# A change to a kernel

A Trainium2 kernel in raw Bass for eight cores. Each change is traced through the code before it is run; then its result is given, and at the end why.

## The inputs

From the reference program:

~~~python
kernel_name = 'mk_decoder_preln_d1_seqx_r4_006ba0'
~~~

The reference program's inputs, by name, type and shape, before any split over the cores:

~~~text
x: float32 [32, 128, 512]
ctx_512: float32 [32, 128, 128]
L0_attn_W_in: float32 [512, 1536]
L0_attn_b_in: float32 [1536]
L0_attn_W_out: float32 [512, 512]
L0_attn_b_out: float32 [512]
L0_attn_gamma: float32 [512]
L0_attn_beta: float32 [512]
L0_ffn_W_r: float32 [8, 512]
L0_ffn_b_r: float32 [8]
L0_ffn_W1: float32 [2048, 512]
L0_ffn_b1: float32 [2048]
L0_ffn_W2: float32 [512, 2048]
L0_ffn_b2: float32 [512]
L0_ffn_A1: float32 [8, 8, 512]
L0_ffn_B1: float32 [8, 2048, 8]
L0_ffn_A2: float32 [8, 8, 2048]
L0_ffn_B2: float32 [8, 512, 8]
~~~

## The kernel

This version passes the check below. Parts that the changes do not touch are left out, as marked.

~~~python
from contextlib import ExitStack
import numpy as np
import concourse.bass as bass
from concourse import mybir
F32 = mybir.dt.float32
F16 = mybir.dt.float16
ALU = mybir.AluOpType
ACT = mybir.ActivationFunctionType
AX = mybir.AxisListType
NCORES = 8
P = 128
BATCH, S, D = 32, 128, 512
ROWS = BATCH // NCORES
GB = 2
NG = ROWS // GB
T = GB * S
KC = D // P
F = 2048
FC = F // P
NH, KVH, DH = 32, 8, 16
HPG = NH // KVH
PAIRS = NH // 2
SLOT = 64
# ... lines 24 to 28 left out
SCORE_SCALE = DH ** -0.5
# ... lines 30 to 36 left out
SM = 2.0 ** 6
SH = 2.0 ** 4
RING = 4
# ... lines 40 to 42 left out
    def __init__(self, sem, per_group, by=1):
        self.sem, self.per_group, self.by = sem, per_group, by
    def count(self, g, k=None):
        k = self.per_group if k is None else k
        return g * (self.per_group * self.by) + k * self.by
class Chain:
    def __init__(self, eng, sig):
        self.eng, self.sig, self.g, self.n = eng, sig, 0, 0
# ... lines 51 to 55 left out
    def link(self, instruction):
        self.step(instruction)
        self.eng.wait_ge(self.sig.sem, self.sig.count(self.g, self.n))
    def end(self):
        assert self.n == self.sig.per_group, (self.sig.sem, self.n)
def build(nc, x_d, keys_d, ctx_d, kconst_d, w_in_d, cols_d, b_kv_d, w_out_d, b_out_d,
          a1r_d, b_r_d, w1t_d, w2t_d, b2_d, b1t_d, a2t_d, b2t_d, rope_d, kd_d, out_d):
    ctx = ExitStack()
    with ctx:
        def sb(name, shape, dt=F32):
            return ctx.enter_context(nc.sbuf_tensor(name, shape, dt))
        def sem(name):
            return ctx.enter_context(nc.semaphore(name))
        def sig(name, per_group, by=1):
            return Signal(sem(name), per_group, by)
        region_a = sb("w_in_and_w_out_then_w2", [P, 2 * FC * D], F16)
# ... lines 72 to 75 left out
        w1 = sb("w1", [P, 2, KC, F], F16)
        a1r = sb("a1r", [P, KC, 2, U1W], F16)
        a2 = sb("a2", [P, FC, 2, ER], F16)
        lb1h = sb("lb1h", [P, F], F16)
        lb1l = sb("lb1l", [ER, F], F16)
        lb2h = sb("lb2h", [P, D], F16)
        lb2l = sb("lb2l", [ER, D], F16)
# ... lines 83 to 91 left out
        idf = sb("idf", [P, P])
        idb = sb("idb", [P, P], F16)
# ... lines 94 to 97 left out
        ones16 = sb("ones16", [P, 1], F16)
# ... lines 99 to 109 left out
        junk = [t[:, 1, 0:D // 2].bitcast(F16) for t in xn1]
        def halves(flat):
            return flat.bitcast(F16).rearrange("p (a k t) -> p a k t", a=2, k=KC)
        xnT0 = sb("xnT0_then_h3T", [P, 2 * KC * T], F16)
# ... lines 114 to 119 left out
        EX = sb("EX", [P, 2, HPG * P])
        prs = [t.bitcast(F16).rearrange("p (b h n) -> p b h n", b=GB, h=2)
# ... lines 122 to 129 left out
        qas0 = sb("qas0", [P, 2, KC, T], F16)
# ... lines 131 to 134 left out
        t2s = ffn_scratch[:, 512:1024].bitcast(F16).rearrange("p (s a t) -> p s a t", s=2, a=2)
        HS = ffn_scratch[:, 1024:1536].rearrange("p (s t) -> p s t", s=2)
        def pairs(flat):
            return flat.bitcast(F16).rearrange("p (q t) -> p q t", t=P)
        QxT = [[pairs(KV0[:, 0, :, :].rearrange("p h n -> p (h n)")), pairs(t)]
               for t in (ffn_scratch[:, 0:1024], part_b(6))]
        ex = [EX[:, 0, :], EX[:, 1, :], *(Q2[:, i, :] for i in range(2))]
        exh, exl = ([t[:, i * HPG * P:(i + 1) * HPG * P] for t in ts for i in range(2)]
                    for ts in ((qas0[:, 0].rearrange("p k t -> p (k t)"), KV0[:, 1, 0, :].bitcast(F16)),
                               (qas0[:, 1].rearrange("p k t -> p (k t)"), ffn_scratch[:, 1024:1536].bitcast(F16))))
        keys = part_b(6)[:, 0:ROWS * S].rearrange("p (r t) -> p r t", r=ROWS)
        khl = part_b(6)[:, ROWS * S:].bitcast(F16).rearrange("p (a r t) -> p a r t", a=2, r=ROWS)
        kx = sb("kx", [P, GB, KVH, 2, P], F16)
        vst = sb("vst", [P, GB, P])
# ... lines 149 to 155 stand in the diff
        rt = sb("rt", [P, GB, U1W])
        lg = sb("lg", [P, GB, NE])
        top = sb("top", [P, 5, GB])
        sel = sb("sel", [P, 8, GB, NE])
        sume = sb("sume", [P, GB])
        rho = sb("rho", [P, GB])
        w1st = sb("w1st", [P, GB])
        rho1 = sb("rho1", [P, GB])
# ... lines 164 to 166 left out
        zz = routing[:, 2 * GB * ER:4 * GB * ER].bitcast(F16).rearrange("p (b k h e) -> p b k h e", b=GB, k=2, h=2)
        drho = routing[:, 4 * GB * ER:4 * GB * ER + GB * P].rearrange("p (b n) -> p b n", b=GB)
        zT = sb("zT", [P, 2, T], F16)
        rhoB = sb("rhoB", [P, T])
        hs = sb("hs", [P, 2, FC, T], F16)
        u2, us, z2f, z2g = (T2[:, i // 2, (i % 2) * GB * ER:(i % 2 + 1) * GB * ER].rearrange("p (b e) -> p b e", b=GB)
                            for i in range(4))
        z2s = sin[:, 0:GB * ER].bitcast(F16).rearrange("p (b h e) -> p b h e", b=GB, h=2)
        z2T = cos[:, 0:GB * P // 2].bitcast(F16).rearrange("p (b t) -> p b t", b=GB)
# ... lines 176 to 182 left out
        banks = [ctx.enter_context(nc.psum_tensor(f"bank{i}", [P, 512], F32)) for i in range(8)]
        FB, UB, AB = banks[0:2], banks[2], banks[3:8]
        YL = AB[0:2]
        HB = [[FB[0], AB[3], AB[4], FB[1]] + [(third, FB[0], FB[1])[(c - 4) % 3] for c in range(4, FC)] for third in (AB[0], AB[2])]
        UBv = UB[:, :].rearrange("p (b h e) -> p b h e", b=4, h=2)
        TURN_B = [[FB[0], FB[1]], [FB[0], FB[1]]]
        KV_B = [[[AB[3], AB[4]], [UB, AB[0]]], [[FB[0], FB[1]], [UB, AB[0]]]]
        Q_B = [[AB[1], AB[2]], [FB[0], FB[1]]]
        A_B = [AB[3], UB]
        Y_B = [[AB[4], AB[3]], [FB[0], FB[1]]]
# ... lines 193 to 234 left out
        qa_hi = sig("qa_high", GB)
        qa_lo = sig("qa_low", GB)
        y_ps = sig("y_in_psum", GB)
        x1_rdy = sig("x1_ready", GB)
        stats2 = sig("stats2_ready", GB)
        norm2 = sig("norm2_ready", GB)
        q2_rdy = sig("q_normed", GB)
        qx_hi = sig("qx_high", GB)
# ... lines 243 to 254 stand in the diff
        ex_hi_v = sig("exp_high_by_vector", KVH * GB // 2)
        ex_lo_v = sig("exp_low_by_vector", KVH * GB // 2)
        ex_lo_p = sig("exp_low_by_pool", KVH * GB // 2)
        pv_done = sig("pv_done", KVH * GB)
        on_rdy = sig("attention_normed", 2 * GB)
        x2_rdy = sig("x2_ready", 2 * GB)
        stats3 = sig("stats3_ready", GB)
        norm3 = sig("norm3_ready", GB)
# ... lines 263 to 268 left out
        rho_rdy = sig("rho_ready", 2 * GB)
        zz_rdy = sig("z_parts_ready", 1)
        zT_ps = sig("zT_in_psum", 1)
        zT_rdy = sig("zT_ready", 1)
        drho_rdy = sig("rho_diagonal_ready", GB)
        rho_ps = sig("rho_rows_in_psum", 1)
        rhoB_rdy = sig("rho_rows_ready", 1)
        dve_s1 = sig("vector_step_stats1", GB)
# ... lines 277 to 283 stand in the diff
        pool_x = sig("pool_step_x", 2 * GB)
        f1_ps = sig("hidden1_in_psum", FC)
        h1_rdy = sig("hidden1_ready", FC)
        f2_ps = sig("hidden2_in_psum", FC)
        h2_rdy = sig("hidden2_ready", FC)
        t2_rdy = sig("weighted2_ready", FC)
        t2_hi = sig("weighted2_high", FC)
        t2_lo = sig("weighted2_low", FC)
# ... lines 292 to 322 left out
        W_OUT = 2 * KC
        BEFORE_W2 = n_pieces - KC
        POOL_PIECES = [W_OUT + 4, W_OUT + 5]
        slot_of = [0, 1, 2, 3, 5, 6, 7, 8, 4, 9, 10, 11, 4, 13, 12, 13, 12, 14, 15, 4, 14]
        def staged(i, rows=P):
            shape = pieces[i][1]
            place, first, _ = stages[slot_of[i]]
            v = places[place][0:rows, first:first + int(np.prod(shape))]
# ... lines 331 to 345 left out
        def _(sp):
            def load_piece(i):
                if i >= BEFORE_W2:
                    sp.wait_ge(x1_rdy.sem, x1_rdy.count(NG - 1))
                if split_before(i):
                    wait_split(sp, split_before(i))
                for (r0, r1), src in pieces[i][0]:
                    sp.dma_start(staged(i)[r0:r1], src).then_inc(s_stage[slot_of[i]], 16)
            def spread_keys(g):
                for a in range(2):
                    for i, part in enumerate((0, 0, 1)):
# ... lines 357 to 362 stand in the diff
                load_piece(i)
                if i == 1:
                    sp.dma_start(X[:, 1, :, :], x_d[GB:2 * GB].rearrange("b s d -> s b d")).then_inc(x_in[1], 16)
            sp.dma_start(bkv[:, :], b_kv_d.partition_broadcast(P)).then_inc(s_bkv, 16)
            for i in range(KC, W_OUT):
                load_piece(i)
            sp.dma_start(rope[:, :, :], rope_d).then_inc(s_rope, 16)
            load_piece(W_OUT)
            sp.dma_start(keys[:, :, :], keys_d.rearrange("b n t -> n b t")).then_inc(s_kc, 16)
            sp.dma_start(bout[:, :], b_out_d.partition_broadcast(P)).then_inc(s_rows, 16)
            sp.dma_start(b2b[:, :], b2_d.partition_broadcast(P)).then_inc(s_rows, 16)
            sp.dma_start(brb[:, :], b_r_d.partition_broadcast(P)).then_inc(s_rows, 16)
            for i in range(W_OUT + 1, W_OUT + 6):
                load_piece(i)
            sp.wait_ge(s_khi, 1)
            sp.wait_ge(s_klo, 1)
            sp.dma_start(kd_d.rearrange("a b n t -> n a b t"), khl[:, :, :, :]).then_inc(s_kd, 16)
            sp.dma_start(vst[:, :, :], ctx_d[0:GB].rearrange("b t n -> t b n")).then_inc(v_in.sem, 16)
            sp.wait_ge(s_pconst, N_PCONST)
            for a in range(2):
                at = a * SLOT + 3 * DH
# ... lines 384 to 397 stand in the diff
                    sp.dma_start(out_d[g * GB + b], OUT[:, b, :]).then_inc(out_st.sem, 16)
            sp.wait_ge(out_st.sem, out_st.count(NG - 1))
        @block.gpsimd
        def _(pool):
            for i, v in enumerate((EPS, -0.5, -1.0, SA)):
                pool.memset(small[:, i, :], v).then_inc(s_pconst, 1)
            pool.memset(idf[:, :], 0.0).then_inc(s_pconst, 1)
            pool.memset(idb[:, :], 0.0).then_inc(s_pconst, 1)
            pool.wait_ge(s_pconst, N_PCONST - 4)
            for m in (idf, idb):
# ... lines 408 to 410 left out
            n1, l1, xc, turned = Chain(pool, pool_n1), Chain(pool, pool_l1), Chain(pool, pool_x), Chain(pool, pool_rot)
            def rsqrt(chain, dst, src, scratch):
                n = src.shape[-1]
                chain.link(pool.tensor_tensor(scratch, src, small[:, 0, 0:n], ALU.add))
                return pool.tensor_tensor(dst, scratch, small[:, 1, 0:n], ALU.pow)
            def low_weights(i, part=0, parts=1):
                low = pieces[i][3]
                rows, n = low.shape[0], pieces[i][1][0] // parts
                cs = slice(part * n, (part + 1) * n)
                pool.wait_ge(s_hi, i + 1)
                made = pool.tensor_tensor(low[:, cs], staged(i, rows)[:, cs], pieces[i][2][0:rows, cs], ALU.subtract)
                if part == parts - 1:
                    made.then_inc(s_lo_p, 1)
            def norm_scales(g):
# ... lines 425 to 428 left out
                n1.link(pool.tensor_tensor(n[:, 7, :], var, small[:, 0, :], ALU.add))
                n1.link(pool.tensor_tensor(n[:, 2, :], n[:, 7, :], small[:, 0, :], ALU.mult))
                n1.link(pool.tensor_tensor(n[:, 3, :], n[:, 2, :], var, ALU.add))
                pool.tensor_tensor(n[:, 4, :], n[:, 3, :], small[:, 1, :], ALU.pow).then_inc(norm1.sem, 1)
                n1.link(pool.tensor_tensor(n[:, 0, :], n[:, 7, :], small[:, 1, :], ALU.pow))
                n1.link(pool.tensor_tensor(n[:, 1, :], n[:, 0, :], mean, ALU.mult))
# ... lines 435 to 440 left out
            def rotate_parts(g, b):
# ... lines 442 to 445 left out
                turned.link(pool.tensor_tensor(by_cos, kv, cos.unsqueeze(1).to_broadcast([P, 2, ROT]), ALU.mult))
                for o in range(2):
                    turned.link(pool.tensor_tensor(by_sin[:, :, o::2], KV[g][:, b, :, 1 - o:ROT:2],
# ... lines 449 to 457 left out
            def token_weights(g, b):
                w = wn[:, g, b:b + 1]
                pool.wait_ge(norms.sem, norms.count(g, 2 * (b + 1)))
                l1.link(pool.tensor_tensor(w, ss[:, g, b, 0:1], ss[:, g, b, 1:2], ALU.mult))
                l1.link(pool.tensor_tensor(w, w, small[:, 1, 0:1], ALU.pow))
                pool.tensor_tensor(w, w, small[:, 3, 0:1], ALU.mult).then_inc(wn_rdy.sem, 1)
            def query_norm(g, b):
                pool.wait_ge(stats2.sem, stats2.count(g, b + 1))
                rsqrt(xc, nrm[:, g, 8, b:b + 1], mv[:, g, 1, b, 1:2], nrm[:, g, 7, b:b + 1]).then_inc(norm2.sem, 1)
            def low_exp(g, b, u):
# ... lines 468 to 472 left out
                pool.tensor_tensor(exl[i], ex[i], exh[i], ALU.subtract).then_inc(ex_lo_p.sem, 1)
            def ffn_norm(g, b):
                pool.wait_ge(stats3.sem, stats3.count(g, b + 1))
                rsqrt(xc, nrm[:, g, 9, b:b + 1], mv[:, g, 2, b, 1:2], nrm[:, g, 10, b:b + 1]).then_inc(norm3.sem, 1)
            def low_weighted(g, c):
# ... lines 478 to 481 left out
                pool.tensor_tensor(t2s[:, s, 1, :], T2[:, s, :], t2s[:, s, 0, :], ALU.subtract).then_inc(t2_lo.sem, 1)
# ... lines 483 to 485 left out
            pool.memset(Qx[0], 0.0).then_inc(s_pconst, 1)
# ... lines 487 to 497 left out
            xc.begin(0)
            l1.begin(1)
            query_norm(0, 0)
            low_weights(W_OUT + 4, 0, 4)
            query_norm(0, 1)
            for part in (1, 2):
                low_weights(W_OUT + 4, part, 4)
# ... lines 505 to 507 left out
            low_weights(W_OUT + 4, 3, 4)
            low_weights(W_OUT + 5)
            wait_split(pool, W_OUT + 5)
# ... lines 511 to 521 left out
            xc.end()
            xc.begin(1)
# ... lines 524 to 532 left out
            xc.end()
# ... lines 534 to 536 left out
        def _(act):
# ... lines 538 to 582 left out
            def high_values(g, b):
                act.wait_ge(v_in.sem, v_in.count(g))
                if g:
                    act.wait_ge(pv_done.sem, pv_done.count(g - 1, KVH * (b + 1)))
                act.activation(vx[:, b, :, 0:DH], vst[:, b, :].rearrange("p (g e) -> p g e", g=KVH), ACT.Copy, scale=SQ).then_inc(v_hi.sem, 1)
            def high_query(g, b):
                act.wait_ge(q2_rdy.sem, q2_rdy.count(g, b + 1))
                if g:
                    act.wait_ge(qxT_ps.sem, qxT_ps.count(0))
# ... lines 592 to 599 stand in the diff
                n = KVH * b + u
                act.wait_ge(st_ps.sem, st_ps.count(g, n + 1))
                if n >= RING:
                    low = ex_lo_v if n % 2 else ex_lo_p
                    act.wait_ge(low.sem, low.count(g, (n - RING) // 2 + 1))
                act.activation(ex[n % RING], AB[1 + u % 2][:, :], ACT.Exp, scale=SCORE_SCALE / (SQ * SQ), bias=lnsa[:, :]).then_inc(ex_rdy.sem, 1)
            def high_exp(g, b, u):
                n = KVH * b + u
                act.wait_ge(ex_rdy.sem, ex_rdy.count(g, n + 1))
# ... lines 609 to 611 left out
            def high_h3(g, b):
                act.wait_ge(h3T_ps.sem, h3T_ps.count(g, b + 1))
                act.activation(h3T[:, 0, :, b * S:(b + 1) * S], AB[b][:, :].rearrange("p (k t) -> p k t", k=KC), ACT.Copy, scale=SX).then_inc(h3_hi.sem, 1)
# ... lines 615 to 640 left out
            for i in range(KC, W_OUT):
                high_weights(i)
            scale_xn(1, 0)
            wait_split(act, W_OUT)
# ... lines 645 to 649 left out
            high_weights(W_OUT)
            kv_norms(0, 1)
            high_keys()
            make_base(0)
            scale_q(0, 0)
            high_product(0, 1)
            for i in range(W_OUT + 1, W_OUT + 4):
                high_weights(i)
            scale_q(0, 1)
            scale_weights(W_OUT + 4)
            act.wait_ge(s_pconst, N_PCONST)
# ... lines 661 to 681 stand in the diff
                if n % 2:
                    high_exp(0, *divmod(n - 1, KVH))
                if n == 0:
                    high_product(1, 1)
                if n == 1:
                    scale_q(1, 0)
                if n == 5:
                    high_weights(W_OUT + 8)
# ... lines 690 to 693 left out
            router_exps(0)
            high_weights(BEFORE_W2)
            for c in range(FC + 2):
                if c < FC:
                    gelu(0, c, H1, f1_ps, h1_rdy, hs_rdy)
                if c < GB:
                    high_query(1, c)
                if c >= 2:
# ... lines 702 to 710 stand in the diff
                    high_weights(BEFORE_W2 + 1 + W2_HIGH.index(c))
            for n in range(GB * KVH):
                exps(1, *divmod(n, KVH))
                if n % 2:
                    high_exp(1, *divmod(n - 1, KVH))
            high_h3(1, 0)
            high_h3(1, 1)
            router_exps(1)
# ... lines 719 to 728 left out
        def _(dve):
            dve.memset(ones[:, :], 1.0).then_inc(s_const, 1)
            dve.memset(vx[:, :, :, DH:DH + 1], SQ).then_inc(s_const, 1)
# ... lines 732 to 736 left out
            l1, xc, ff, turned = Chain(dve, dve_l1), Chain(dve, dve_x), Chain(dve, dve_ff), Chain(dve, dve_rot)
            def low_weights(i, part=0, parts=1):
                loads, shape, hi, lo, scale = pieces[i]
                rows, n = lo.shape[0], shape[0] // parts
                cs = slice(part * n, (part + 1) * n)
                dve.wait_ge(s_hi, i + 1)
                low = dve.scalar_tensor_tensor(lo[:, cs], staged(i, rows)[:, cs], scale, hi[0:rows, cs], ALU.mult, ALU.subtract)
                if part == parts - 1:
                    low.then_inc(s_lo, 1)
            def low_keys():
                dve.wait_ge(s_khi, 1)
                dve.scalar_tensor_tensor(khl[:, 1], keys[:, :, :], SQ, khl[:, 0], ALU.mult, ALU.subtract).then_inc(s_klo, 1)
            def stats(chain, g, norm, b, sig_):
                chain.link(dve.bn_stats(stat[:, g, b, :], X[:, g, b, :]))
# ... lines 751 to 756 left out
            def norm_x(g):
                dve.wait_ge(norm1.sem, norm1.count(g))
                for b in range(GB):
                    dve.tensor_scalar(xn1[g][:, b, :], X[:, g, b, :], mv[:, g, 0, b, 0:1], nrm[:, g, 4, b:b + 1], ALU.subtract, ALU.mult).then_inc(xn_rdy.sem, 1)
            def low_xn(g, b):
                dve.wait_ge(xn_hi.sem, xn_hi.count(g, b + 1))
                bs = slice(b * S, (b + 1) * S)
                dve.scalar_tensor_tensor(xnT[g][:, 1, :, bs], xn1[g][:, b, :].rearrange("p (k t) -> p k t", k=KC), SX, xnT[g][:, 0, :, bs], ALU.mult, ALU.subtract).then_inc(xn_lo.sem, 1)
# ... lines 765 to 784 left out
            def low_product(g, b):
                dve.wait_ge(pr_hi.sem, pr_hi.count(g, b + 1))
                dve.scalar_tensor_tensor(prs[g][:, b, 1, :], KV[g][:, b, 0, :], wn[:, g, b:b + 1], prs[g][:, b, 0, :], ALU.mult, ALU.subtract).then_inc(pr_lo.sem, 1)
            def make_a(g, b):
                dve.wait_ge(a_ps.sem, a_ps.count(g, b + 1))
                l1.link(dve.tensor_scalar(asum[:, g, b, :], A_B[g][:, b * KC:(b + 1) * KC],
                                          (1.0 - IDENTITY_WEIGHT) / SA, IDENTITY_WEIGHT, ALU.mult, ALU.add))
                l1.link(dve.tensor_scalar(acol[:, g, b, :], asum[:, g, b, :], SQ / (SX * SW), None, ALU.mult))
                dve.scalar_tensor_tensor(bqa[:, g, b, :], asum[:, g, b, :], SQ, bq, ALU.mult, ALU.mult).then_inc(a_rdy.sem, 1)
            def split_qa(g, b):
# ... lines 795 to 798 left out
                dve.tensor_tensor(qas[g][:, 1, :, bs], QA[g][:, b], qas[g][:, 0, :, bs], ALU.subtract).then_inc(qa_lo.sem, 1)
# ... lines 800 to 806 left out
            def make_query(g, b):
                dve.wait_ge(norm2.sem, norm2.count(g, b + 1))
                dve.tensor_scalar(Q2[:, b, :], X[:, g, b, :], mv[:, g, 1, b, 0:1], nrm[:, g, 8, b:b + 1], ALU.subtract, ALU.mult).then_inc(q2_rdy.sem, 1)
            def low_values(g, b):
                dve.wait_ge(v_hi.sem, v_hi.count(g, b + 1))
                dve.scalar_tensor_tensor(vx[:, b, :, DH + 1:], vst[:, b, :].rearrange("p (g e) -> p g e", g=KVH), SQ,
                                         vx[:, b, :, 0:DH], ALU.mult, ALU.subtract).then_inc(v_lo.sem, 1)
            def low_query(g, b):
# ... lines 815 to 836 stand in the diff
                if n >= RING:
                    dve.wait_ge(pv_done.sem, pv_done.count(g, n - RING + 1))
                i = n % RING
                dve.tensor_copy(exh[i], ex[i]).then_inc(ex_hi_v.sem, 1)
                dve.wait_ge(ex_hi_v.sem, ex_hi_v.count(g, n // 2 + 1))
                dve.tensor_tensor(exl[i], ex[i], exh[i], ALU.subtract).then_inc(ex_lo_v.sem, 1)
            def divide_values(g, b, h):
                dve.wait_ge(pv_done.sem, pv_done.count(g, KVH * b + HPG * (h + 1)))
                acc = AB[3 + h][:, 0:NH // 2 * (DH + 1)].rearrange("p (h e) -> p h e", e=DH + 1)
                xc.link(dve.reciprocal(rl[:, h, :].unsqueeze(2), acc[:, :, DH:DH + 1]))
                dve.tensor_tensor(ON[:, h, :].rearrange("p (h e) -> p h e", e=DH), acc[:, :, 0:DH],
                                  rl[:, h, :].unsqueeze(2).to_broadcast([P, NH // 2, DH]), ALU.mult).then_inc(on_rdy.sem, 1)
# ... lines 849 to 852 left out
            def stats_x2(g, b):
                dve.wait_ge(x2_rdy.sem, x2_rdy.count(g, 2 * (b + 1)))
                stats(xc, g, 2, b, stats3)
            def make_h3(g, b):
                dve.wait_ge(norm3.sem, norm3.count(g, b + 1))
                dve.tensor_scalar(XN[:, b, :], X[:, g, b, :], mv[:, g, 2, b, 0:1], nrm[:, g, 9, b:b + 1], ALU.subtract, ALU.mult).then_inc(h3_rdy.sem, 1)
            def low_h3(g, b):
                dve.wait_ge(h3_hi.sem, h3_hi.count(g, b + 1))
                bs = slice(b * S, (b + 1) * S)
                dve.scalar_tensor_tensor(h3T[:, 1, :, bs], AB[b][:, :].rearrange("p (k t) -> p k t", k=KC), SX, h3T[:, 0, :, bs], ALU.mult, ALU.subtract).then_inc(h3_lo.sem, 1)
            def spread(v):
                return v.unsqueeze(2).to_broadcast([P, GB, NE])
            def first_of(logits, top_, mask):
                xc.link(dve.tensor_tensor(sel[:, 0], logits, spread(top_), ALU.is_equal))
                xc.link(dve.tensor_tensor(sel[:, 1], sel[:, 0], descend[:, :].unsqueeze(1).to_broadcast([P, GB, NE]), ALU.mult))
                xc.link(dve.tensor_reduce(top[:, 3, :].unsqueeze(2), sel[:, 1], AX.X, ALU.max))
                xc.link(dve.tensor_tensor(mask, sel[:, 1], spread(top[:, 3, :]), ALU.is_equal))
            def read_router(g, b):
                dve.wait_ge(u1_ps.sem, u1_ps.count(g, b + 1))
                xc.link(dve.tensor_reduce(rt[:, b, :].unsqueeze(2), AB[0][:, b * 2 * U1W:(b + 1) * 2 * U1W].rearrange("p (h w) -> p w h", h=2), AX.X, ALU.add))
            def rank(g):
                xc.link(dve.scalar_tensor_tensor(lg[:, :, :], rt[:, :, ER:U1W], 1.0 / (SX * SW), brb[:, :].unsqueeze(1).to_broadcast([P, GB, NE]), ALU.mult, ALU.add))
                xc.step(dve.tensor_reduce(top[:, 1, :].unsqueeze(2), lg[:, :, :], AX.X, ALU.max, negate=True))
                xc.link(dve.tensor_reduce(top[:, 0, :].unsqueeze(2), lg[:, :, :], AX.X, ALU.max))
                first_of(lg[:, :, :], top[:, 0, :], sel[:, 2])
                xc.link(dve.scalar_tensor_tensor(sel[:, 3], sel[:, 2], -HUGE, lg[:, :, :], ALU.mult, ALU.add))
                dve.tensor_reduce(top[:, 2, :].unsqueeze(2), sel[:, 3], AX.X, ALU.max).then_inc(top_rdy.sem, 1)
            def route(g):
# ... lines 881 to 886 left out
                xc.step(masked(0, 2))
                xc.link(dve.tensor_tensor(sel[:, 5], sel[:, 4], sel[:, 2], ALU.subtract))
                xc.link(masked(1, 5))
                xc.link(dve.tensor_scalar(zz[:, :, :, 0, :], zf[:, :, :, :], 1.0 / SW, None, ALU.mult))
                dve.scalar_tensor_tensor(zz[:, :, :, 1, :].rearrange("p b k e -> p (b k) e"), zf[:, :, :, :].rearrange("p b k e -> p (b k) e"), 1.0 / SW,
                                         zz[:, :, :, 0, :].rearrange("p b k e -> p (b k) e"), ALU.mult, ALU.subtract).then_inc(zz_rdy.sem, 1)
                dve.wait_ge(rho_rdy.sem, rho_rdy.count(g))
                for b in range(GB):
                    dve.tensor_scalar(drho[:, b, :], idf[:, :], rho[:, b:b + 1], None, ALU.mult).then_inc(drho_rdy.sem, 1)
            def finish_routing(g):
                dve.wait_ge(zT_ps.sem, zT_ps.count(g))
                dve.tensor_copy(zT[:, :, :], AB[0][:, 0:T].bitcast(F16).rearrange("p (k t) -> p k t", k=2)).then_inc(zT_rdy.sem, 1)
                dve.wait_ge(rho_ps.sem, rho_ps.count(g))
                dve.tensor_scalar(rhoB[:, :], AB[1][:, 0:T], SH, None, ALU.mult).then_inc(rhoB_rdy.sem, 1)
                dve.wait_ge(rhoB_rdy.sem, rhoB_rdy.count(g))
            def expert_weights(g):
                ff.begin(g)
                ff.step(dve.tensor_scalar(rho1[:, :], rho[:, :], 1.0, None, ALU.add))
                ff.link(dve.reciprocal(w1st[:, :], sume[:, :]))
                ff.link(dve.tensor_tensor(both[:, :], rho1[:, :], w1st[:, :], ALU.mult))
                ff.link(dve.tensor_scalar(w1st[:, :], w1st[:, :], 1.0 / (SH * SW), None, ALU.mult))
# ... lines 908 to 919 left out
            def low_sum(g, c):
                dve.wait_ge(hs_hi.sem, hs_hi.count(g, c + 1))
                dve.tensor_tensor(hs[:, 1, c, :], HS[:, c % 2, :], hs[:, 0, c, :], ALU.subtract).then_inc(hs_lo.sem, 1)
            def adapter_out(g):
# ... lines 924 to 926 left out
                ff.link(dve.tensor_reduce(T2[:, 0, :].rearrange("p (b e) -> p b e", e=ER).unsqueeze(3),
# ... lines 928 to 931 left out
                ff.link(masked(z2f[:, :, :], us[:, :, :], 2))
                ff.link(masked(z2g[:, :, :], u2[:, :, :], 5))
                ff.link(dve.tensor_tensor(z2f[:, :, :], z2f[:, :, :], z2g[:, :, :], ALU.add))
                ff.link(dve.tensor_scalar(z2s[:, :, 0, :], z2f[:, :, :], 1.0 / SW, None, ALU.mult))
                dve.scalar_tensor_tensor(z2s[:, :, 1, :], z2f[:, :, :], 1.0 / SW, z2s[:, :, 0, :], ALU.mult, ALU.subtract).then_inc(z2_rdy.sem, 1)
            def keep_z2(g):
                dve.wait_ge(z2T_ps.sem, z2T_ps.count(g))
                dve.tensor_copy(z2T[:, :, :], UB[:, 0:GB * S // 2].bitcast(F16).rearrange("p (b t) -> p b t", b=GB)).then_inc(z2T_rdy.sem, 1)
# ... lines 940 to 964 left out
            for i in range(KC, W_OUT):
# ... lines 966 to 974 left out
            low_weights(W_OUT)
# ... lines 976 to 978 left out
            for i in range(W_OUT + 1, W_OUT + 3):
# ... lines 980 to 982 left out
            l1.begin(1)
            xc.begin(0)
            make_x1(0, 0)
            stats_x1(0, 0)
            split_qa(0, 1)
            dve.wait_ge(s_pconst, N_PCONST)
            make_query(0, 0)
            low_weights(W_OUT + 3)
# ... lines 991 to 997 stand in the diff
                take_max(0, 0, u)
# ... lines 999 to 1020 stand in the diff
                    split_exp(0, *divmod(n, KVH))
                if n == 1:
                    low_product(1, 1)
                if n == 4:
                    split_qa(1, 0)
                if n == 5:
                    make_a(1, 1)
                if n == 7:
                    end_row(0, 0, 0)
                if n == 2:
                    low_weights(W_OUT + 7)
                if n == 10:
                    low_weights(W_OUT + 8)
# ... lines 1034 to 1057 left out
            read_router(0, 1)
            rank(0)
            route(0)
            xc.end()
            finish_routing(0)
            xc.begin(1)
            for b in range(GB):
                make_query(1, b)
            expert_weights(0)
# ... lines 1067 to 1076 stand in the diff
                        take_max(1, c // 4 - 1, u)
                if c >= 2:
                    low_sum(0, c - 2)
                if c in (4, 6):
                    low_values(1, c // 2 - 2)
                if 1 <= c <= FC:
                    weigh_hidden(0, c - 1)
                if c in W2_LOW:
                    i, half = divmod(W2_LOW.index(c), 2)
                    low_weights(BEFORE_W2 + i, half, 2)
# ... lines 1087 to 1116 left out
            xc.end()
# ... lines 1118 to 1134 left out
        def _(pe):
# ... lines 1136 to 1142 left out
            def turn(src, b, bank, src_count, done):
                pe.wait_ge(*src_count)
                for k in range(KC):
                    last = pe.transpose(bank[:, k * P:(k + 1) * P], src[:, b, k * P:(k + 1) * P], idf[:, :])
                last.then_inc(done.sem, 1)
            def turn_xn(g, b):
                if g:
                    pe.wait_ge(xg_rdy.sem, xg_rdy.count(0, b + 1))
                turn(xn1[g], b, TURN_B[g][b], (xn_rdy.sem, xn_rdy.count(g, b + 1)), xnT_ps)
            def turn_h3(g, b):
# ... lines 1153 to 1156 left out
                turn(XN, b, AB[b], (h3_rdy.sem, h3_rdy.count(g, b + 1)), h3T_ps)
# ... lines 1158 to 1177 left out
            def project_q(g, c):
                if c % 2 == 0:
                    if g == 0:
                        wait_split(pe, W_OUT)
# ... lines 1182 to 1201 left out
            def project_y(g, b, chunks):
                if chunks[0] == 0:
                    pe.wait_ge(qa_lo.sem, qa_lo.count(g, b + 1))
                    if g == 0:
                        wait_split(pe, W_OUT + 1)
                        pe.wait_ge(kv_rdy.sem, kv_rdy.count(0, 2))
                        if b:
                            pe.wait_ge(a_rdy.sem, a_rdy.count(0))
                    else:
                        pe.wait_ge(qa_rdy.sem, qa_rdy.count(1))
                for c in chunks:
                    for xp, wp in PASSES:
                        last = mm(Y_B[g][b][:, :], qas[g][:, xp, c, b * S:(b + 1) * S], w_out[:, wp, c, :],
# ... lines 1215 to 1230 stand in the diff
                    pe.wait_ge(rhoB_rdy.sem, rhoB_rdy.count(0))
                for q in range(PAIRS):
                    dst = AB[1 + q // 8][:, :].bitcast(F16)[:, (q % 8) * P:(q % 8 + 1) * P]
# ... lines 1234 to 1239 stand in the diff
                if u == 0:
                    pe.wait_ge(qxT_a.sem, qxT_a.count(g, b + 1))
                    pe.wait_ge(kx_in.sem, kx_in.count(g))
                    pe.wait_ge(s_kconst, 32)
                    if (g, b) == (0, 0):
                        pe.wait_ge(x1_rdy.sem, x1_rdy.count(0))
                    if (g, b) == (1, 0):
                        pe.wait_ge(h2_rdy.sem, h2_rdy.count(0, 3))
                if u == 4:
                    pe.wait_ge(qxT_b.sem, qxT_b.count(g, b + 1))
                if n >= 2:
                    pe.wait_ge(max_done.sem, max_done.count(g, n - 1))
                for q in range(2):
                    last = mm(bank[:, q * 2 * P:(q + 1) * 2 * P], QxT[g][b][:, 2 * u + q, :],
                              kx[:, b, u, :, :].rearrange("p h t -> p (h t)"), start=True, stop=True)
                last.then_inc(sc_ps.sem, 1)
# ... lines 1256 to 1261 stand in the diff
                    pe.wait_ge(ex_rdy.sem, ex_rdy.count(g, n - 1))
                for a in range(2):
                    last = mm(AB[1 + u % 2][:, a * 2 * P:(a + 1) * 2 * P], kx[:, b, u, a, :],
                              QxT[g][b][:, 2 * u:2 * u + 2, :].rearrange("p q t -> p (q t)"), start=True, stop=True)
                last.then_inc(st_ps.sem, 1)
            def weigh_values(g, b, u):
# ... lines 1268 to 1274 stand in the diff
                pe.wait_ge(low.sem, low.count(g, n // 2 + 1))
                high = ex_hi_v if n % 2 else ex_hi_a
                pe.wait_ge(high.sem, high.count(g, n // 2 + 1))
                for a in range(2):
                    for q in range(2):
                        at = (HPG * (u % 4) + 2 * q + a) * (DH + 1)
                        out = AB[3 + u // 4][:, at:at + DH + 1]
                        cs = slice((a * 2 + q) * P, (a * 2 + q + 1) * P)
                        hi, lo = exh[n % RING][:, cs], exl[n % RING][:, cs]
                        mm(out, hi, vx[:, b, u, 0:DH + 1], start=True, stop=False, skip_group_check=True)
                        mm(out[:, 0:DH], hi, vx[:, b, u, DH + 1:], start=False, stop=False, skip_group_check=True)
                        last = mm(out, lo, vx[:, b, u, 0:DH + 1], start=False, stop=True, skip_group_check=True)
                last.then_inc(pv_done.sem, 1)
            def adapter_and_router(g, b):
                pe.wait_ge(h3_lo.sem, h3_lo.count(g, b + 1))
                at = b * 2 * U1W
                bs = slice(b * S, (b + 1) * S)
                for k in range(KC):
                    mm(AB[0][:, at:at + 2 * U1W], h3T[:, 0, k, bs], a1r[:, k, :, :].rearrange("p h w -> p (h w)"),
                       start=(k == 0), stop=False, skip_group_check=True)
                    last = mm(AB[0][:, at:at + U1W], h3T[:, 1, k, bs], a1r[:, k, 0, :], start=False, stop=(k == KC - 1), skip_group_check=True)
                last.then_inc(u1_ps.sem, 1)
            def turn_routing(g):
                pe.wait_ge(zz_rdy.sem, zz_rdy.count(g))
                for k in range(2):
                    for b in range(GB):
                        dst = AB[0][:, 0:T].bitcast(F16)[:, (k * GB + b) * S:(k * GB + b + 1) * S]
# ... lines 1302 to 1304 left out
                for b in range(GB):
                    last = mm(AB[1][:, b * S:(b + 1) * S], ones[:, :], drho[:, b, :], start=True, stop=True)
                last.then_inc(rho_ps.sem, 1)
            def hidden(g, c):
                if c == 0:
                    pe.wait_ge(h3_lo.sem, h3_lo.count(g))
                    if g == 0:
                        wait_split(pe, BEFORE_W2)
# ... lines 1313 to 1334 left out
            def down(c, at, hi, lo, first):
                mm(UB[:, at:at + 2 * ER], hi, a2[:, c, :, :].rearrange("p h e -> p (h e)"), start=first, stop=False, skip_group_check=True)
                return mm(UB[:, at:at + ER], lo, a2[:, c, 0, :], start=False, stop=(c == FC - 1), skip_group_check=True)
# ... lines 1338 to 1356 left out
            def width_out(g, b, c):
                if b == 0 and c % KC == 0:
                    wait_split(pe, BEFORE_W2 + c // KC + 1)
# ... lines 1360 to 1370 left out
            def turn_z2(g):
                pe.wait_ge(z2_rdy.sem, z2_rdy.count(g))
                for b in range(GB):
                    dst = UB[:, 0:GB * S // 2].bitcast(F16)[:, b * S:(b + 1) * S]
# ... lines 1375 to 1382 left out
            keep_warm(AB[0], WARM_UP[0])
            turn_xn(0, 0)
            turn_xn(0, 1)
            keep_warm(AB[0], WARM_UP[1])
# ... lines 1387 to 1391 left out
            project_kv(0, 1, 1)
            project_q(0, 0)
            project_q(0, 1)
            sum_tokens(0, 0)
            project_q(0, 2)
            project_q(0, 3)
            project_kv(1, 0, 0)
            project_y(0, 0, range(KC))
# ... lines 1400 to 1424 stand in the diff
                if n >= LAG:
                    weigh_values(0, *divmod(n - LAG, KVH))
                if n == 3:
                    sum_tokens(1, 1)
                if 12 <= n < 12 + KC:
                    project_y(1, 0, [n - 12])
                if n == 17:
                    turn_h3(0, 0)
            project_y(1, 1, range(KC))
            wait_split(pe, W_OUT + 2)
# ... lines 1435 to 1439 left out
            keep_warm(AB[1], WARM_UP[2])
# ... lines 1441 to 1449 left out
            for c in range(FC + 2):
                at = divmod(2 * (c - 4), KVH)
                if AHEAD + 3 <= c < FC:
                    hidden(0, c)
                if 4 <= c < 12:
                    scores_for_max(1, *at)
# ... lines 1456 to 1460 left out
                    second_hidden(0, c - 1)
                if c >= FC:
                    w2_next(W2_BESIDE[0])
                if c == 1:
                    hidden(0, AHEAD + 1)
                if c >= 3:
                    second_down(0, c - 3)
                if c >= 4:
# ... lines 1469 to 1477 stand in the diff
                    hidden(0, AHEAD + 2)
            second_down(0, FC - 1)
            w2_next(W2_BESIDE[0])
            for n in range(GB * KVH + LAG):
                if n < GB * KVH:
                    shifted_scores(1, *divmod(n, KVH))
                if n >= LAG:
                    weigh_values(1, *divmod(n - LAG, KVH))
# ... lines 1486 to 1538 left out
def kernel(**inputs):
# ... lines 1540 to 1545 left out
    kconst = np.zeros((DH, GB, KVH, S), np.float16)
    kconst[0:2] = SM
# ... lines 1548 to 1575 left out
    args.append(nc.dram_tensor("keys_split", (2, ROWS, P, S), F16, kind="Internal").ap())
# ... lines 1577 to 1580 left out
~~~

## The check

Each version is built for the chip and then run in the instruction-level simulator with its race detector on. The run must end, and the outputs must be finite and agree with the reference within bounds. A version can fail by a data race, a semaphore race, a deadlock, NaN or inf, wrong values, a read of memory that it has not written, or a refusal by the build. The simulator fills memory that was never written with NaN and refuses most reads of bytes that still belong to an earlier tile. The race detector takes semaphore waits and drains, with what follows from them, as order. Queue order serves between TensorE's matmuls and transposes, except in the row-tile case below; on another engine it does not order a compute instruction's write after an earlier compute instruction's read, whatever the distance. It also counts as data races, when nothing orders them, two engines on one PSUM bank and 32-partition quadrant, reads included; two matmuls from different row tiles of one tiling mode into one bank and quadrant; and two Pool instructions in which different Q7 cores both read or both write the same 16 partitions, the cores being counted from each operand's start partition. A wait on an engine's compute instruction covers its earlier compute instructions. Most reads of SBUF or PSUM bytes last written under another tensor's name are refused, padding included.

## Change 1, to the kernel above

~~~diff
--- before.py
+++ after.py
@@ -149,7 +149,8 @@
         vx = sb("vx", [P, GB, KVH, 2 * DH + 1], F16)
         Qx0 = sb("Qx0", [P, NH, SLOT], F16)
         Qx = [Qx0[:, :, :], XN[:, :, :].rearrange("p b n -> p (b n)").bitcast(F16).rearrange("p (h e) -> p h e", h=NH)]
-        negm = sb("negm", [P, GB, NH])
+        negm = sb("negm", [P, GB, 2, PAIRS])
+        mT = sb("mT", [NH, GB, 2, P], F16)
         fence = sb("fence", [P, 1])
         table_load = sb("table_load", [P, 1])
         rl = sb("rl", [P, 2, NH // 2])
@@ -243,12 +244,14 @@
         qx_lo = sig("qx_low", GB)
         v_hi = sig("v_high", GB)
         v_lo = sig("v_low", GB)
-        qxT_ps = sig("qxT_in_psum", 4 * GB)
-        qxT_a = sig("qxT_first_half", 2 * GB)
-        qxT_b = sig("qxT_second_half", 2 * GB)
+        qxT_ps = sig("qxT_in_psum", 2 * GB)
+        qxT_a = sig("qxT_first_half", GB)
+        qxT_b = sig("qxT_second_half", GB)
         sc_ps = sig("scores_for_max_in_psum", KVH * GB)
         max_done = sig("max_taken", KVH * GB)
-        mp_rdy = sig("max_parts_ready", GB)
+        mT_ps = sig("max_rows_in_psum", GB)
+        mT_rdy = sig("max_rows_split", GB)
+        mT_in = [sig(f"max_rows_in_queries_of_row{b}", 4, 16) for b in range(GB)]
         st_ps = sig("shifted_scores_in_psum", KVH * GB)
         ex_rdy = sig("exp_ready", KVH * GB)
         ex_hi_a = sig("exp_high_by_scalar", KVH * GB // 2)
@@ -277,7 +280,7 @@
         dve_l1 = sig("vector_step_l1", 2 * GB)
         dve_rot = sig("vector_step_rotation", 3)
         dve_s2 = sig("vector_step_stats2", GB)
-        dve_x = sig("vector_step_x", 30 - GB)
+        dve_x = sig("vector_step_x", 29 - GB)
         pool_n1 = sig("pool_step_norm1", NORM_STEPS)
         pool_l1 = sig("pool_step_l1", 2 * GB)
         pool_rot = sig("pool_step_rotation", 3)
@@ -357,6 +360,12 @@
                         at = a * SLOT + i * DH
                         sp.dma_start(kx[at:at + DH, :, :, a, :],
                                      kd_d[part, g * GB:(g + 1) * GB].rearrange("b (g d) t -> d b g t", d=DH)).then_inc(kx_in.sem, 16)
+            def store_max(g, b):
+                sp.wait_ge(mT_rdy.sem, mT_rdy.count(g, b + 1))
+                for a in range(2):
+                    for i in range(2):
+                        at = a * SLOT + 3 * DH + i
+                        sp.dma_start(QxT[g][b][at:at + 1, :, :], mT[a * PAIRS:(a + 1) * PAIRS, b, i, :]).then_inc(mT_in[b].sem, 16)
             sp.dma_start(cols[:, :], cols_d).then_inc(s_cols, 16)
             sp.dma_start(X[:, 0, :, :], x_d[0:GB].rearrange("b s d -> s b d")).then_inc(x_in[0], 16)
             for i in range(KC):
@@ -384,14 +393,19 @@
                 sp.dma_start(kx[at:at + DH, :, :, a, :], kconst_d).then_inc(s_kconst, 16)
             sp.wait_ge(s_kd, 16)
             spread_keys(0)
-            for i in range(W_OUT + 6, BEFORE_W2):
-                load_piece(i)
+            load_piece(W_OUT + 6)
+            store_max(0, 0)
+            load_piece(W_OUT + 7)
+            store_max(0, 1)
+            load_piece(W_OUT + 8)
             sp.wait_ge(v_lo.sem, v_lo.count(0))
             sp.dma_start(vst[:, :, :], ctx_d[GB:2 * GB].rearrange("b t n -> t b n")).then_inc(v_in.sem, 16)
             sp.wait_ge(st_ps.sem, st_ps.count(0))
             spread_keys(1)
             for i in range(BEFORE_W2, n_pieces):
                 load_piece(i)
+            for b in range(GB):
+                store_max(1, b)
             for g in range(NG):
                 for b in range(GB):
                     sp.wait_ge(out_rdy.sem, out_rdy.count(g, b + 1))
@@ -592,8 +606,8 @@
                     act.wait_ge(h3T_ps.sem, h3T_ps.count(0))
                 act.activation(Qx[b].rearrange("p h (s e) -> p h s e", e=DH)[:, :, 0:3:2, :],
                                Q2[:, b, :].rearrange("p (h e) -> p h e", h=NH).unsqueeze(2).to_broadcast([P, NH, 2, DH]), ACT.Copy, scale=SQ).then_inc(qx_hi.sem, 1)
-            def second_queries(g, b, turn):
-                act.wait_ge(qxT_ps.sem, qxT_ps.count(g, 2 * (2 * turn + b) + 2))
+            def second_queries(g, b):
+                act.wait_ge(qxT_ps.sem, qxT_ps.count(g, 2 * b + 2))
                 src = AB[2][:, :].bitcast(F16).rearrange("p (q t) -> p q t", t=P)
                 act.activation(QxT[g][b][:, PAIRS // 2:, :], src, ACT.Copy).then_inc(qxT_b.sem, 1)
             def exps(g, b, u):
@@ -661,21 +675,19 @@
             act.wait_ge(s_const, N_CONST)
             high_query(0, 0)
             high_weights(W_OUT + 4)
-            second_queries(0, 0, 0)
+            second_queries(0, 0)
             high_query(0, 1)
             kv_norms(1, 0)
             make_base(1)
             scale_weights(W_OUT + 5)
             high_weights(W_OUT + 5)
-            second_queries(0, 1, 0)
+            second_queries(0, 1)
             wait_split(act, W_OUT + 5)
             high_product(1, 0)
             high_values(0, 0)
             high_values(0, 1)
-            second_queries(0, 0, 1)
             kv_norms(1, 1)
             high_weights(W_OUT + 6)
-            second_queries(0, 1, 1)
             high_weights(W_OUT + 7)
             for n in range(GB * KVH):
                 exps(0, *divmod(n, KVH))
@@ -702,9 +714,8 @@
                     high_hidden(0, c - 2)
                 if 1 <= c <= FC:
                     gelu(0, c - 1, H2, f2_ps, h2_rdy, t2_rdy)
-                for b, turn, at in ((0, 0, 3), (1, 0, 5), (0, 1, 10), (1, 1, 14)):
-                    if c == at:
-                        second_queries(1, b, turn)
+                if c in (3, 5):
+                    second_queries(1, c // 2 - 1)
                 if c in (2, 4):
                     high_values(1, c // 2 - 1)
                 if c in W2_HIGH:
@@ -815,22 +826,23 @@
                 if g:
                     dve.wait_ge(qxT_ps.sem, qxT_ps.count(0))
                     dve.wait_ge(h3T_ps.sem, h3T_ps.count(0))
-                xc.link(dve.memset(Qx[b][:, :, 3 * DH:SLOT if b else 3 * DH + 2], 0.0))
+                if b:
+                    xc.link(dve.memset(Qx[b][:, :, 3 * DH:SLOT], 0.0))
                 dve.wait_ge(qx_hi.sem, qx_hi.count(g, b + 1))
                 dve.scalar_tensor_tensor(Qx[b][:, :, DH:2 * DH], Q2[:, b, :].rearrange("p (h e) -> p h e", h=NH), SQ, Qx[b][:, :, 0:DH], ALU.mult, ALU.subtract).then_inc(qx_lo.sem, 1)
-            def first_queries(g, b, turn):
-                dve.wait_ge(qxT_ps.sem, qxT_ps.count(g, 2 * (2 * turn + b) + 1))
+            def first_queries(g, b):
+                dve.wait_ge(qxT_ps.sem, qxT_ps.count(g, 2 * b + 1))
                 src = AB[1][:, :].bitcast(F16).rearrange("p (q t) -> p q t", t=P)
                 dve.tensor_copy(QxT[g][b][:, 0:PAIRS // 2, :], src).then_inc(qxT_a.sem, 1)
             def take_max(g, b, u):
                 dve.wait_ge(sc_ps.sem, sc_ps.count(g, KVH * b + u + 1))
-                dve.tensor_reduce(negm[:, b, HPG * u:HPG * (u + 1)], AB[3 + u % 2][:, :].rearrange("p (h t) -> p h t", h=HPG),
+                dve.tensor_reduce(negm[:, b, :, 2 * u:2 * u + 2].rearrange("p a q -> p q a"), AB[3 + u % 2][:, :].rearrange("p (q a t) -> p q a t", q=2, a=2),
                                   AX.X, ALU.max, negate=True).then_inc(max_done.sem, 1)
             def split_max(g, b):
-                dve.wait_ge(max_done.sem, max_done.count(g, KVH * (b + 1)))
-                hi, lo = (Qx[b][:, :, 3 * DH + i] for i in range(2))
-                xc.link(dve.tensor_scalar(hi, negm[:, b, :], 1.0 / SM, None, ALU.mult))
-                dve.scalar_tensor_tensor(lo, negm[:, b, :], 1.0 / SM, hi, ALU.mult, ALU.subtract).then_inc(mp_rdy.sem, 1)
+                dve.wait_ge(mT_ps.sem, mT_ps.count(g, b + 1))
+                rows = (AB[1], AB[3])[b][0:NH, 0:P]
+                xc.link(dve.tensor_scalar(mT[:, b, 0, :], rows, 1.0 / SM, None, ALU.mult))
+                dve.scalar_tensor_tensor(mT[:, b, 1, :], rows, 1.0 / SM, mT[:, b, 0, :], ALU.mult, ALU.subtract).then_inc(mT_rdy.sem, 1)
             def split_exp(g, b, u):
                 n = KVH * b + u
                 dve.wait_ge(ex_rdy.sem, ex_rdy.count(g, n + 1))
@@ -991,7 +1003,7 @@
             low_query(0, 0)
             make_x1(0, 1)
             stats_x1(0, 1)
-            first_queries(0, 0, 0)
+            first_queries(0, 0)
             make_query(0, 1)
             bias_kv(1, 0)
             for u in range(KVH):
@@ -999,22 +1011,19 @@
                 if u == 1:
                     low_query(0, 1)
                 if u == 4:
-                    first_queries(0, 1, 0)
+                    first_queries(0, 1)
                 if u == 5:
                     bias_kv(1, 1)
-            split_max(0, 0)
             for u in range(KVH):
                 take_max(0, 1, u)
-                if u == 0:
-                    first_queries(0, 0, 1)
                 if u == 1:
+                    split_max(0, 0)
                     low_product(1, 0)
                 if u in (2, 3):
                     low_values(0, u - 2)
                 if u == 6:
                     make_a(1, 0)
             split_max(0, 1)
-            first_queries(0, 1, 1)
             low_weights(W_OUT + 6)
             for n in range(GB * KVH):
                 if n % 2:
@@ -1067,10 +1076,9 @@
             for c in range(FC + 2):
                 if c in (1, 2):
                     low_query(1, c - 1)
-                for b, turn, at in ((0, 0, 3), (1, 0, 5), (0, 1, 10), (1, 1, 14)):
-                    if c == at:
-                        first_queries(1, b, turn)
-                if c in (8, 12):
+                if c in (3, 5):
+                    first_queries(1, c // 2 - 1)
+                if c in (10, 14):
                     split_max(1, c // 4 - 2)
                 if 4 <= c < 12:
                     for u in (2 * (c % 4), 2 * (c % 4) + 1):
@@ -1215,16 +1223,12 @@
                                   start=(c == 0 and (xp, wp) == PASSES[0]), stop=(c == KC - 1 and (xp, wp) == PASSES[-1]))
                 if chunks[-1] == KC - 1:
                     last.then_inc(y_ps.sem, 1)
-            def turn_queries(g, b, turn_):
-                t = 2 * turn_ + b
-                if turn_ == 0:
-                    pe.wait_ge(qx_lo.sem, qx_lo.count(g, b + 1))
-                    pe.wait_ge(qx_hi.sem, qx_hi.count(g, b + 1))
-                else:
-                    pe.wait_ge(mp_rdy.sem, mp_rdy.count(g, b + 1))
-                if t:
-                    pe.wait_ge(qxT_a.sem, qxT_a.count(g, t))
-                    pe.wait_ge(qxT_b.sem, qxT_b.count(g, t))
+            def turn_queries(g, b):
+                pe.wait_ge(qx_lo.sem, qx_lo.count(g, b + 1))
+                pe.wait_ge(qx_hi.sem, qx_hi.count(g, b + 1))
+                if b:
+                    pe.wait_ge(qxT_a.sem, qxT_a.count(g, b))
+                    pe.wait_ge(qxT_b.sem, qxT_b.count(g, b))
                 elif g == 0:
                     pe.wait_ge(qa_rdy.sem, qa_rdy.count(0))
                 else:
@@ -1234,6 +1238,11 @@
                     last = pe.transpose(dst, Qx[b][:, 2 * q:2 * q + 2, :].rearrange("p h e -> p (h e)"), idb[:, :])
                     if q % 8 == 7:
                         last.then_inc(qxT_ps.sem, 1)
+            def turn_max(g, b):
+                pe.wait_ge(max_done.sem, max_done.count(g, KVH * (b + 1)))
+                if b == 0:
+                    pe.wait_ge(qxT_a.sem, qxT_a.count(g))
+                pe.transpose((AB[1], AB[3])[b][0:NH, 0:P], negm[:, b, :, :].rearrange("p a q -> p (a q)"), idf[:, :]).then_inc(mT_ps.sem, 1)
             def scores_for_max(g, b, u):
                 n = KVH * b + u
                 bank = AB[3 + u % 2]
@@ -1256,6 +1265,7 @@
             def shifted_scores(g, b, u):
                 n = KVH * b + u
                 if u == 0:
+                    pe.wait_ge(mT_in[b].sem, mT_in[b].count(g))
                     pe.wait_ge(qxT_a.sem, qxT_a.count(g))
                     pe.wait_ge(qxT_b.sem, qxT_b.count(g))
                 if n >= 2:
@@ -1268,7 +1278,7 @@
                 n = KVH * b + u
                 if u == 0:
                     pe.wait_ge(v_lo.sem, v_lo.count(g, b + 1))
-                    pe.wait_ge(max_done.sem, max_done.count(g))
+                    pe.wait_ge(mT_rdy.sem, mT_rdy.count(g))
                 if u % 4 == 0 and b:
                     pe.wait_ge(on_rdy.sem, on_rdy.count(g, u // 4 + 1))
                 low = ex_lo_v if n % 2 else ex_lo_p
@@ -1400,25 +1410,25 @@
             sum_tokens(0, 1)
             project_kv(1, 0, 1)
             project_y(0, 1, range(KC))
-            turn_queries(0, 0, 0)
+            turn_queries(0, 0)
             project_kv(1, 1, 0)
             for u in range(KVH):
                 scores_for_max(0, 0, u)
                 if u == 1:
                     project_kv(1, 1, 1)
                 if u == 3:
-                    turn_queries(0, 1, 0)
+                    turn_queries(0, 1)
                 if u in (4, 6):
                     project_q(1, u // 2 - 2)
             for u in range(KVH):
                 scores_for_max(0, 1, u)
-                if u == 0:
-                    turn_queries(0, 0, 1)
+                if u == 1:
+                    turn_max(0, 0)
                 if u in (1, 3):
                     project_q(1, 2 + u // 2)
                 if u == 4:
                     sum_tokens(1, 0)
-            turn_queries(0, 1, 1)
+            turn_max(0, 1)
             for n in range(GB * KVH + LAG):
                 if n < GB * KVH:
                     shifted_scores(0, *divmod(n, KVH))
@@ -1469,9 +1479,10 @@
                     sum_down(0, c - 4)
                 if 4 <= c < 12:
                     scores_for_max(1, at[0], at[1] + 1)
-                for b, turn_, at in ((0, 0, 2), (1, 0, 4), (0, 1, 9), (1, 1, 13)):
-                    if c == at:
-                        turn_queries(1, b, turn_)
+                if c in (2, 4):
+                    turn_queries(1, c // 2 - 1)
+                if c in (9, 13):
+                    turn_max(1, c // 4 - 2)
                 if c == 2:
                     keep_warm(UB, WARM_UP[3])
                 if c == 3:
~~~

### Trace

1. The hunks in order.
- `negm` becomes [P, 2, 2, 16]; new `mT` is [32, 2, 2, 128] F16.
- `qxT_ps`, `qxT_a` and `qxT_b` halve to 4, 2 and 2 per group. `mp_rdy` goes; `mT_ps`, `mT_rdy` and two `mT_in` (4 per group, by 16) come.
- `dve_x` drops from 28 to 27.
- SP gains `store_max`, issued between pieces 14, 15 and 16, and after the w2 pieces for group 1.
- ACT and DVE lose the second query copies. `low_query` loses its memset for b=0. `take_max` writes in (a, q) order, and `split_max` reads AB[1] or AB[3].
- PE loses the second turn and gains `turn_max`. `shifted_scores` waits on `mT_in`, `weigh_values` on `mT_rdy`.

2. Head order. `scores_for_max` puts pair q at `bank[:, q * 2 * P:(q + 1) * 2 * P]`, with kx half a and key t inside. The reduction reads (q a t) and writes `negm[:, b, :, 2 * u:2 * u + 2]` as (q a). At u=0, heads 0..3 go to (0,0),(1,0),(0,1),(1,1); at u=3 the pairs are 6 and 7, at u=7 they are 14 and 15. The flattened column is a*16+q. After the transpose, row a*16+q holds head 2q+a over query tokens. `store_max` copies rows a*16..a*16+15 into partition a*64+48+i, axes (q, t). `turn_queries` puts head-in-pair a, element e of pair q at partition a*64+e. The same places result as from the old columns 48 and 49 of Qx. Layout holds.

3. Does the first copy carry zeros in rows 48 and 49? For b=0, `pool.memset(Qx[0], 0.0)` covers all 64 columns. ACT writes segments 0 and 2, DVE segment 1, and nothing writes segment 3 any more. Both engines wait for `s_pconst` before these writes. For b=1, XN has held h3 by group 1, but `if b:` keeps the memset of 48..63. Unshifted scores are therefore right in both groups.

4. The removed memset was also a link. Does `low_query(0, 0)` still see Q2, written by DVE just before? It waits for `qx_hi`, which ACT gives after waiting for `q2_rdy`; that path orders it. For the chain, one link is lost with b=0 and `split_max` keeps one per row, so 28 becomes 27, matching the constant.

5. Operands. The transpose takes SBUF fp32 [128, 32] with `idf` [128, 128] and writes fp32 [32, 128] on partitions 0..31, 512 bytes in one bank. Both DVE operations start at partition 0, and `scalar_tensor_tensor` has one PSUM input and one SBUF input. Each DMA has 2048 F16 elements on each side, no cast, [1, 16, 128] against [16, 128]. The destination stays within one partition in its later dims, as the Trainium skill's DMA page requires. Whether the builder minds the leading 1 is not shown; counts and the non-unit dims agree.

6. AB[1] for b=0. Could `turn_max(0, 0)` overwrite queries not yet copied? It waits for `qxT_a.count(g)`, 2 in group 0 and 4 in group 1, so both `first_queries` have read AB[1]. AB[2] is not touched. The next printed writer is `shifted_scores(g, 0, 0)`: `mT_in[0]` at 64 follows the DMAs, which follow `mT_rdy`, which follows both DVE reads. Between them, project_q(1) uses FB, sum_tokens(1) uses UB, and group 0's hidden banks from c=4 are AB[0] and FB. No two engines meet in AB[1] in printed code.

7. AB[3] for b=1. `turn_max(g, 1)` waits for all 16 `max_done`, so `take_max` has left the bank. The next use is `weigh_values(g, 0, 0)`, held by `mT_rdy.count(g)`, 2 then 4. That replaces the `max_done` wait and covers the later read too. Hidden chunk 1 in AB[3] belongs to early c; scores in group 1 already wait for `h2_rdy` at 3. The body of `width_out` is left out, so its banks are not guessed at.

8. DMA into QxT: are all earlier writes and reads over? `max_done` at 8(b+1) follows the score matmuls reading it. Those from u=4 waited for `qxT_b`, and u=0 for `qxT_a`. `turn_max` waits on that, and the DVE and SP waits follow, so reads and both copies precede the DMA. PE then waits for the full 64, all four DMAs, before the first shifted score of that row. In group 1 it waits for 128. The DMA page warns about intermediate counts on a shared semaphore; only complete batches are awaited, and group 1's batch begins after PE has passed the first wait.

9. Reuse of `mT` and `negm`. `split_max(1, 0)` overwrites what group 0's DMAs read. It waits for `mT_ps` at 3, given by a PE instruction behind PE's `mT_in[0]` wait. Row 1 has the same path through `mT_in[1]`. `take_max(1, 0, 0)` waits for a score after both group 0 transposes on PE, so `negm` is free. In-group, the second operation of `split_max` reads mT high after `xc.link`.

10. Deadlock in group 0. SP stops at `store_max(0, 0)` before loading piece 15. DVE reaches `split_max(0, 0)` after take_max(0,1,1), and PE issues scores (0,1,0) and (0,1,1) first, then `turn_max(0, 0)`. The scores need max_done 7 and 8 at most. ACT's `high_weights(W_OUT + 7)` waits for piece 15, but both `second_queries`, `high_product(1, 0)` and `high_values` stand before it, so DVE needs nothing behind that block. `store_max(0, 1)` needs 16 maxima. PE's sum_tokens(1,0) needs low_product(1,0), which DVE issues right after split_max(0,0). Piece 16 then needs piece 14 split; DVE's low_weights(14) follows split_max(0,1), while ACT has had piece 14 since before the stores. ACT uses piece 16 only at n=5. No cycle.

11. Group 1 by trips. PE turns queries at c=2 and 4; copies run at c=3 and 5. Scores run at c=4..11. `turn_max` at 9 gives 9//4-2=0, at 13 gives 1; `split_max` at 10 gives 0, at 14 gives 1. Row 0's maxima end at c=7 and row 1's at c=11. SP reaches `store_max(1, 0)` only after piece 20, whose slot needs piece 17 split. `W2_LOW` is left out, but these splits do not need `mT_in`: PE's first such wait comes after the loop. Output stores come later and the maxima do not depend on them.

12. Removed turns: does another wait lose cover? `high_query(1, b)` and `low_query(1, b)` wait for `qxT_ps.count(0)`, now 4, which is the last read of Qx in group 0. XN's h3 writes come after attention. Nothing printed still names `mp_rdy`.

13. Space grows by 1 KiB per partition for `mT`; the total cannot be formed from the printed lines. Semaphores grow by three net.

14. Weighing: no fault was reached. The riskiest access is the DMA into rows 48, 49, 112 and 113 of QxT, closed by `mT_rdy` on SP and by `pe.wait_ge(mT_in[b].sem, mT_in[b].count(g))` before the shifted scores. The remaining doubt is in left-out lines: space, the DMA's shape check, and banks late in the hidden loop. The forecast is a pass.

Verdict before the run: it passes the check (chance of passing: 85 in 100).

### Result

The version passed the check. It also gave the right result on a Trainium2 chip.

## Why change 1 passed

A near version failed with a semaphore race:

~~~text
SemaphoreRace: SP (I-107) increments semaphore 178:max_rows_in_queries from 64 to 80 and is not ordered after PE (I-2600)'s wait for it >= 64, which can be met by SP (I-99) (incremented it to 16), SP (I-100) (incremented it to 32), SP (I-101) (incremented it to 48), SP (I-102) (incremented it to 64) and also by SP (I-100) (incremented it to 32), SP (I-101) (incremented it to 48), SP (I-102) (incremented it to 64) and this update: on hardware the wait may pass after either.
~~~

From that version to this one:

~~~diff
--- before.py
+++ after.py
@@ -252,5 +252,5 @@
         mT_ps = sig("max_rows_in_psum", GB)
         mT_rdy = sig("max_rows_split", GB)
-        mT_in = sig("max_rows_in_queries", 4 * GB, 16)
+        mT_in = [sig(f"max_rows_in_queries_of_row{b}", 4, 16) for b in range(GB)]
         st_ps = sig("shifted_scores_in_psum", KVH * GB)
         ex_rdy = sig("exp_ready", KVH * GB)
@@ -366,5 +366,5 @@
                     for i in range(2):
                         at = a * SLOT + 3 * DH + i
-                        sp.dma_start(QxT[g][b][at:at + 1, :, :], mT[a * PAIRS:(a + 1) * PAIRS, b, i, :]).then_inc(mT_in.sem, 16)
+                        sp.dma_start(QxT[g][b][at:at + 1, :, :], mT[a * PAIRS:(a + 1) * PAIRS, b, i, :]).then_inc(mT_in[b].sem, 16)
             sp.dma_start(cols[:, :], cols_d).then_inc(s_cols, 16)
             sp.dma_start(X[:, 0, :, :], x_d[0:GB].rearrange("b s d -> s b d")).then_inc(x_in[0], 16)
@@ -1266,5 +1266,5 @@
                 n = KVH * b + u
                 if u == 0:
-                    pe.wait_ge(mT_in.sem, mT_in.count(g, 4 * (b + 1)))
+                    pe.wait_ge(mT_in[b].sem, mT_in[b].count(g))
                     pe.wait_ge(qxT_a.sem, qxT_a.count(g))
                     pe.wait_ge(qxT_b.sem, qxT_b.count(g))
~~~

The easiest place to break is the wait for the DMAs that put the maxima into the query rows. `store_max` issues four DMAs per row, each adding 16, and PE must know that row 0's four have landed before `shifted_scores(g, 0, 0)`. The line that keeps this right is `mT_in = [sig(f"max_rows_in_queries_of_row{b}", 4, 16) for b in range(GB)]`, with PE waiting on `mT_in[b].count(g)`, 64 and then 128.

The near version used one semaphore with `mT_in.count(g, 4 * (b + 1))`, so row 0 also waited for 64. `turn_max(0, 1)` stands before that wait on PE, so row 1's DMAs can start before the wait is met. The message says so: I-99 to I-102 can meet the wait, but so can I-100, I-101, I-102 and I-107, which is likely row 1's first DMA. I-99 could then still be in flight.

The rule is in the message and in the Trainium skill's DMA page: a DMA's semaphore counts engines that finish independently, so DMAs in flight on one semaphore can fill each other's count. Here a row's semaphore gets its next increments only in group 1. Those need `mT_rdy`, hence a `turn_max` that follows PE's group 0 wait for that row.

The trace in hindsight. The forecast was right, and step 8 decided it: only complete batches are awaited, and group 1's batch starts after PE has passed the wait. The step does not spell out that row 1's batch may overlap row 0's batch and its wait, which is why separate semaphores are needed. Recounted: `qxT_ps` 4, `dve_x` 27, `mT` 1024 bytes, three more semaphores, scores needing 7 and 8. Step 12's "XN's h3 writes come after attention" is not supported by printed lines: `turn_h3(0, 0)` runs at n = 17 inside the loop, and LAG is left out. Step 10's need of `sum_tokens(1, 0)` and step 7's banks of `width_out` also rest on left-out lines. The pass settles the doubts on space and DMA shapes, and the checker's view of late banks.

To carry over. When a change sends several batches of DMAs and a consumer waits for the first batch alone, check whether the next batch can be issued before that wait is met. If it can, and nothing orders it after the first batch's increments either, each batch in flight needs its own semaphore.
